# A change to a kernel

A Trainium2 kernel in raw Bass. Each change is traced through the code before it is run; then its result is given, and at the end why.

## The inputs

The reference program's inputs, by name, type and shape:

~~~text
L0_attn_hidden_states: float32 [1, 2048, 512]
L0_attn_Wqkv: float32 [512, 1536]
L0_attn_q_norm_w: float32 [512]
L0_attn_k_norm_w: float32 [512]
L0_attn_Wo: float32 [512, 512]
L0_ffn_W_router: float32 [8, 512]
L0_ffn_W_sgate: float32 [1, 512]
L0_ffn_Ws_gate_up: float32 [512, 2816]
L0_ffn_Ws_down: float32 [1408, 512]
L0_ffn_We_gate_up: float32 [8, 512, 704]
L0_ffn_We_down: float32 [8, 352, 512]
~~~

## The kernel

This version passes the check below. Parts that the changes do not touch are left out, as marked.

~~~python
import numpy as np
import concourse.bass as bass
from concourse import mybir
from contextlib import ExitStack
FP32 = mybir.dt.float32
FP32R = mybir.dt.float32r
ALU = mybir.AluOpType
ACT = mybir.ActivationFunctionType
P = 128
S = 2048
H = 512
NH, HD = 16, 32
KT = H // P
NB = S // P
WINDOW = 256
WB = WINDOW // P + 1
# ... lines 17 to 22 left out
E, TOP_K, I_MOE, I_SH = 8, 2, 352, 1408
NR = E + 1
# ... lines 25 to 31 left out
TILES = S * TOP_K // P + E - 1
# ... lines 33 to 35 left out
CONST_COLS = C_JOIN + NR
# ... lines 37 to 39 left out
    gu, at = part
# ... lines 41 to 50 left out
carried = {}
def attention_phase(nc, x, xT, Wqkv, q_w, k_w, Wo, trig, ident_in, masks_in, x1_dram, x1T, load_ahead):
    signals = carried["signals"] = ExitStack()
    with ExitStack() as ctx:
        def sb(name, shape, dt=FP32):
# ... lines 56 to 62 stand in the diff
        rot_a, rot_b = sb("rot_a", [P, H]), sb("rot_b", [P, H])
        squares = sb("squares", [P, H])
        kT_hi, kT_lo = sb("kT_hi", [P, KT, KEY_SLOTS, P], FP32R), sb("kT_lo", [P, KT, KEY_SLOTS, P], FP32R)
        qT_hi, qT_lo = sb("qT_hi", [P, 2, KT, P], FP32R), sb("qT_lo", [P, 2, KT, P], FP32R)
        v_ring, v_step = sb("v_ring", [P, RING, H]), sb("v_step", [P, 2, H])
        prob = sb("prob", [P, 2, 4, 2 * P])
        probT = sb("probT", [P, 2, 4, 3, P])
        wo_hi, wo_lo = sb("wo_hi", [P, KT, H], FP32R), sb("wo_lo", [P, KT, H], FP32R)
        ident = sb("ident", [P, P])
        masks = sb("masks", [P, 3, P])
        qw_b, kw_b = sb("qw_b", [P, H]), sb("kw_b", [P, H])
        half = sb("half", [P, 1])
        x_in = sb("x_in", [P, H])
# ... lines 76 to 81 left out
        oT_hi, oT_lo = sb("oT_hi", [P, KT, P], FP32R), sb("oT_lo", [P, KT, P], FP32R)
# ... lines 83 to 94 left out
        w_loaded = [sem(f"w_loaded_{part}") for part in ("q0", "q1", "k0", "k1", "v0", "v1", "o")]
        ident_loaded, const_loaded, masks_loaded = map(sem, ("ident_loaded", "const_loaded", "masks_loaded"))
        x_loaded, xT_loaded, cs_loaded = sem("x_loaded"), sem("xT_loaded"), [sem(f"cs_loaded{i}") for i in range(2)]
        x1_stored = sem("x1_stored")
        w_hi_made, w_lo_made, cleared, one_made = map(sem, ("w_hi_made", "w_lo_made", "cleared", "one_made"))
        norm_mm, norm_made = sem("norm_mm"), sem("norm_made")
        q_mm, k_mm, v_mm, qT_mm, kT_mm = map(sem, ("q_mm", "k_mm", "v_mm", "qT_mm", "kT_mm"))
        score_mm, probT_mm, pv_mm = map(sem, ("score_mm", "probT_mm", "pv_mm"))
        rrep_mm, wo_mm, x1T_mm = map(sem, ("rrep_mm", "wo_mm", "x1T_mm"))
        xT_hi_made, q_sq, k_sq, v_made, exp_made = map(sem, ("xT_hi_made", "q_sq", "k_sq", "v_made", "exp_made"))
        probT_act, rrep_made, oT_hi_made = map(sem, ("probT_act", "rrep_made", "oT_hi_made"))
        x1T_made, qT_hi_made, kT_hi_made = map(sem, ("x1T_made", "qT_hi_made", "kT_hi_made"))
        xT_lo_made, q_weighted, k_weighted, merged, maxed = map(sem, ("xT_lo_made", "q_weighted", "k_weighted", "merged", "maxed"))
        probT_dve, rinv_made, rinv_spread, oT_made, oT_lo_made = map(sem, ("probT_dve", "rinv_made", "rinv_spread", "oT_made", "oT_lo_made"))
        res_made, bn_made, mv_made, x1_made = map(sem, ("res_made", "bn_made", "mv_made", "x1_made"))
        qT_lo_made, kT_lo_made = map(sem, ("qT_lo_made", "kT_lo_made"))
        early_masked = sem("early_masked")
        q_var, k_var, q_rms, k_rms, q_cs, k_cs = map(sem, ("q_var", "k_var", "q_rms", "k_rms", "q_cs", "k_cs"))
        q_part, k_part, q_rot, k_rot = map(sem, ("q_part", "k_part", "q_rot", "k_rot"))
        own_made, v_step_made = sem("own_made"), sem("v_step_made")
        ln_var, ln_rstd, kT_copied = map(sem, ("ln_var", "ln_rstd", "kT_copied"))
# ... lines 116 to 122 stand in the diff
        def projected(a, c):
            return proj_ps[:, 0, :] if a else (score_ps[:, 0, :], score_ps[:, 1, :], oT_ps[:, 0, :])[c]
        def out_ps(b):
            return oT_ps if b == NB - 1 else proj_ps
# ... lines 127 to 132 left out
        def rotate_cos(queue, engine, a, c, temp_a, scaled, weighted, part):
# ... lines 134 to 137 left out
            engine.tensor_tensor(temp_a.rearrange("p (h d) -> p h d", d=HD), heads, cos, ALU.mult).then_inc(part, 1)
        def rotate_sin(queue, engine, a, c, temp_a, temp_b, part, rotated):
# ... lines 140 to 142 left out
            lo, hi = slice(0, HD // 2), slice(HD // 2, HD)
            engine.tensor_tensor(b[:, :, lo], heads[:, :, hi], sin[:, :, lo].to_broadcast([P, NH, HD // 2]), ALU.mult).then_inc(part, 1)
            engine.tensor_tensor(b[:, :, hi], heads[:, :, lo], sin[:, :, hi].to_broadcast([P, NH, HD // 2]), ALU.mult).then_inc(part, 1)
            wait(queue, part, 3 * (a + 1))
            engine.tensor_tensor(heads, temp_a.rearrange("p (h d) -> p h d", d=HD), b, ALU.add).then_inc(rotated, 1)
        def sync_program(sp, beside):
            def load_xT(b):
                sp.dma_start(xT_in[:, :, :], xT.rearrange("(k p) t -> p k t", p=P)[:, :, b * P:(b + 1) * P]).then_inc(xT_loaded, 16)
            def load_trig(b):
# ... lines 152 to 158 stand in the diff
                    load_wqkv(c, i)
            for i in range(2):
                load_wqkv(2, i)
            sp.dma_start(masks[:, :, :], masks_in).then_inc(masks_loaded, 16)
            sp.dma_start(wo_raw, Wo.rearrange("(k p) n -> p k n", p=P)).then_inc(w_loaded[6], 16)
# ... lines 164 to 166 left out
            for s in range(0, NB + 2):
# ... lines 168 to 175 left out
                if has(s - 1):
                    wait(sp, res_made, s - 1)
                    sp.dma_start(x_in[:, :], x[(s - 1) * P:s * P, :]).then_inc(x_loaded, 16)
                if has(s - 2):
                    wait(sp, x1_made, s - 1)
                    sp.dma_start(x1_dram[(s - 2) * P:(s - 1) * P, :], x1[:, s % 2, :]).then_inc(x1_stored, 16)
                    if s < NB + 1:
                        wait(sp, x1_stored, 16 * (s - 1))
# ... lines 184 to 241 left out
                    copy_keys(s)
                beside(s, g)
# ... lines 244 to 250 stand in the diff
                nc.scalar.copy(wo_hi[:, k, :], wo_raw[:, k, :]).then_inc(w_hi_made, 1)
            def exps(s, g, pair):
                wait(act, maxed, 2 * (4 * s + g) + pair + 1)
                seen = slice(0, 2 * P if s else P)
                for h in (2 * pair, 2 * pair + 1):
                    head = 4 * g + h
                    nc.scalar.activation(prob[:, g % 2, h, seen], score_ps[:, h, seen], ACT.Exp, bias=nbias[:, s % 2, head:head + 1], scale=1.0,
                                         accum_out=rsum[:, s % 2, head:head + 1]).then_inc(exp_made, 1)
            def probT_out(n):
                wait(act, probT_mm, 2 * n + 2)
                wait(act, pv_mm, n - 1)
                nc.scalar.copy(probT[:, n % 2, 2:4, 0:2, :], probT_ps[1][:, 0, :].rearrange("p (h w t) -> p h w t", h=2, w=2)).then_inc(probT_act, 1)
            def split_xT(b):
                wait(act, xT_loaded, 16 * (b + 1))
                wait(act, v_mm, b - 1)
                nc.scalar.copy(xT_hi[:, b % 2, :, :], xT_in[:, :, :]).then_inc(xT_hi_made, 1)
            def square(a, c, weighted, squared):
                if a:
                    wait(act, weighted, a + 1)
                else:
                    wait(act, (q_mm, k_mm)[c], 1)
                nc.scalar.activation(squares[:, :], projected(a, c), ACT.Square, accum_out=ssq[:, c:c + 1]).then_inc(squared, 1)
            def take_q(a):
                wait(act, qT_mm, a + 1)
                nc.scalar.copy(qT_hi[:, a % 2, :, :], tiled(turned_ps[:, 0, :])).then_inc(qT_hi_made, 1)
            def take_k(a):
                wait(act, kT_mm, a + 1)
                nc.scalar.copy(kT_hi[:, :, key_slot(a % RING), :], tiled(keys_ps(a)[:, 0, :])).then_inc(kT_hi_made, 1)
            def take_v(a):
                wait(act, v_mm, a + 1)
# ... lines 281 to 284 left out
                nc.scalar.copy(v_ring[:, a % RING, :], projected(a, 2)).then_inc(v_made, 1)
# ... lines 286 to 307 left out
            for s, g in steps():
# ... lines 309 to 311 left out
                if g == 2 and has(s - 1):
                    wait(act, oT_made, s)
                    nc.scalar.copy(oT_hi[:, :, :], tiled(oT[:, :])).then_inc(oT_hi_made, 1)
# ... lines 315 to 318 left out
                if g == 1 and has(s - 1):
                    wait(act, rrep_mm, s)
                    wait(act, oT_lo_made, s - 1)
                    nc.scalar.copy(oT[:, :], turned_ps[:, 0, :]).then_inc(rrep_made, 1)
                if g == 0 and has(s - 3):
                    wait(act, x1T_mm, s - 2)
                    nc.scalar.copy(x1T[:, :, (s - 3) * P:(s - 2) * P], tiled(turned_ps[:, 0, :])).then_inc(x1T_made, 1)
# ... lines 326 to 338 left out
                if g == 2 and has(a):
                    take_v(a)
# ... lines 341 to 347 stand in the diff
                dve.wait_ge(w_hi_made, 6 + k + 1)
                nc.vector.tensor_tensor(wo_lo[:, k, :], wo_raw[:, k, :], wo_hi[:, k, :].bitcast(FP32), ALU.subtract).then_inc(w_lo_made, 1)
            def masked_max(s, g, pair):
                done = 2 * (4 * s + g) + pair + 1
                heads = slice(2 * pair, 2 * pair + 2)
                wait(dve, score_mm, done)
                both = [P, 2, P]
                if s < 2:
                    nc.vector.tensor_tensor(score_ps[:, heads, 0:P], score_ps[:, heads, 2 * P:3 * P], early.unsqueeze(1).to_broadcast(both), ALU.add).then_inc(early_masked, 1)
                    wait(dve, early_masked, done)
                else:
                    nc.vector.copy_predicated(score_ps[:, heads, 0:P], own.unsqueeze(1).to_broadcast(both), score_ps[:, heads, 2 * P:3 * P]).then_inc(merged, 1)
                    wait(dve, merged, done - 16)
                seen = slice(0, 2 * P if s else P)
# ... lines 362 to 366 left out
            def weigh(a, c, w_b, mm, weighted):
# ... lines 368 to 371 left out
                nc.vector.tensor_tensor(qk[:, c, :], projected(a, c), w_b[:, :], ALU.mult).then_inc(weighted, 1)
# ... lines 373 to 404 left out
            for s, g in steps():
# ... lines 406 to 416 left out
                if g == 0 and has(s - 1):
# ... lines 418 to 420 left out
                    nc.vector.tensor_copy(spread[:, :].rearrange("p (h d) -> p h d", d=HD), rinv[:, :].unsqueeze(2).to_broadcast([P, NH, HD])).then_inc(rinv_spread, 1)
                if g == 0 and has(s - 2):
                    wait(dve, res_made, s - 1)
# ... lines 424 to 426 left out
                if g == 1 and has(s - 2):
                    wait(dve, ln_rstd, s - 1)
                    wait(dve, x1_stored, 16 * (s - 3))
                    wait(dve, x1T_mm, s - 3)
                    nc.vector.tensor_scalar(x1[:, s % 2, :], res[:, :], mv[:, 0:1], rstd[:, 0:1], ALU.subtract, ALU.mult).then_inc(x1_made, 1)
                if g == 2 and has(s - 1):
                    wait(dve, oT_hi_made, s)
                    nc.vector.tensor_tensor(oT_lo[:, :, :], tiled(oT[:, :]), oT_hi[:, :, :].bitcast(FP32), ALU.subtract).then_inc(oT_lo_made, 1)
# ... lines 435 to 438 left out
                if g == 0 and has(a):
                    weigh(a, 0, qw_b, q_mm, q_weighted)
# ... lines 441 to 443 left out
                if g == 1 and has(a):
                    weigh(a, 1, kw_b, k_mm, k_weighted)
# ... lines 446 to 449 left out
                if g == 3 and has(s - 1):
                    wait(dve, wo_mm, s)
                    wait(dve, x1_made, s - 1)
                    wait(dve, x_loaded, 16 * s)
# ... lines 454 to 467 stand in the diff
                    last = nc.tensor.transpose(out[:, 0, k * P:(k + 1) * P], src[:, k * P:(k + 1) * P], ident[:, :])
                return last
            def scores(s, g):
                j = s % RING
                seen = slice(window(j), window(j) + WB)
                for turn in range(3):
                    for h in range(4):
                        rows = slice(HD * h, HD * h + HD)
                        q = (qT_lo if turn == 2 else qT_hi)[rows, s % 2, g, :]
                        k = (kT_lo if turn == 0 else kT_hi)[rows, g, seen, :]
                        if turn == 0:
                            wait(pe, exp_made, NH * s + 4 * g - 3 + h)
                        last = nc.tensor.matmul(score_ps[:, h, 0:WB * P], q, k, start=(turn == 0), stop=(turn == 2))
                        if turn == 2 and h % 2:
                            last.then_inc(score_mm, 1)
            def prob_transposes(n):
                for pair in range(2):
                    wait(pe, exp_made, 4 * n + 2 * pair + 2)
                    wait(pe, probT_act if pair else probT_dve, n)
                    for h in range(2):
                        for w in range(2):
                            at = (2 * h + w) * P
                            last = nc.tensor.transpose(probT_ps[pair][:, 0, at:at + P], prob[:, n % 2, 2 * pair + h, w * P:(w + 1) * P], ident[:, :])
                    last.then_inc(probT_mm, 1)
            def values(n):
                s, g = divmod(n, 4)
                if g == 0:
                    wait(pe, v_made, s + 1)
                    wait(pe, v_step_made, s + 1)
                    wait(pe, oT_made, s)
                wait(pe, probT_dve, n + 1)
                wait(pe, probT_act, n + 1)
                wait(pe, own_made, 2 * n + 2)
                for w, v in enumerate((v_ring[:, (s - 2) % RING, :], v_ring[:, (s - 1) % RING, :], v_step[:, s % 2, :])):
                    for h in range(4):
                        head = 4 * g + h
                        last = nc.tensor.matmul(oT_ps[HD * h:HD * h + HD, 0, g * P:(g + 1) * P], v[:, head * HD:(head + 1) * HD],
                                                probT[:, n % 2, h, w, :], start=(w == 0), stop=(w == WB - 1))
                last.then_inc(pv_mm, 1)
            def turned_taken(s, g):
                if g == 0:
                    wait(pe, x1T_made, min(s - 2, NB))
                elif g == 1:
                    wait(pe, rrep_made, min(s, NB))
                elif g == 2:
# ... lines 513 to 515 left out
            pe.wait_ge(one_made, 1)
            pe.wait_ge(const_loaded, 16 * 2)
            nc.tensor.matmul(score_ps[:, 3, :], one_row, norm_w[:, 0, :], start=True, stop=True)
# ... lines 519 to 533 stand in the diff
                behind = has(n // 4)
                if has(s):
                    if g == 0:
# ... lines 537 to 548 left out
                part, done = [], None
                if g == 0 and has(a):
                    wait(pe, xT_lo_made, a + 1)
                    if a > 1:
                        wait(pe, v_made, a)
# ... lines 554 to 572 stand in the diff
                if behind and has((s - 3, s - 1, a, a)[g]):
                    wait(pe, probT_dve, n + 1)
                if g == 0 and has(s - 3):
# ... lines 576 to 583 left out
                if g == 3 and has(a):
                    wait(pe, k_rot, a + 1)
                    turned(qk[:, 1, :]).then_inc(kT_mm, 1)
                if part:
                    project(*part, range(KT // 2, KT)).then_inc(done, 1)
                if has((n - 1) // 4):
# ... lines 590 to 596 stand in the diff
    cos, sin = np.cos(freqs), np.sin(freqs)
    trig = np.stack([np.concatenate([cos, cos], 1), np.concatenate([-sin, sin], 1)], 1).astype(np.float32)
    lane = np.arange(P)
    own = lane[None, :] <= lane[:, None]
    masks = np.stack([own, own.T, np.where(own, 0.0, NEG)], 1).astype(np.float32)
    tables = np.zeros((P, CONST_COLS), np.float32)
    tables[:, C_IDENT:C_IDENT + P] = np.eye(P)
    tables[:, C_BEFORE:C_BEFORE + P] = lane[:, None] < lane[None, :]
    tables[:, C_IOTA:C_IOTA + P] = lane[None, :]
    tables[:, C_TOKEN:C_STEP] = np.arange(NB + 1)[None, :] * P + lane[:, None]
    tables[:, C_STEP:C_STEP + TILES] = np.arange(TILES)[None, :] * P
    tables[:, C_JOIN:C_JOIN + NR] = lane[:, None] % (P // KT) == np.arange(NR)[None, :]
    return trig, tables, masks
def ffn_phase(nc, W_router_gate, Ws_gu, Ws_down, We_gu, We_down, ident_in, index_in, x1_dram, factor_dram, x1T, gu_raw, gu_loaded, out):
    TN = 512
# ... lines 612 to 614 left out
    HK = KT // 2
    GU = 2 * I_MOE
    DK = (I_MOE + P - 1) // P
    DN = [min(P, I_MOE - u * P) for u in range(DK)]
    PAIRS = TOP_K * NB
    RAW, HALVES = 3, 3
    ROUTE_AT, PREFIX_AT, INDEX_AT, FIRST_TILE_AT, SUMS_AT, STATS_AT = 3, 5, 9, 12, 37, 40
    LAST = NB - 1
    sum_dram = nc.dram_tensor("sum_dram", (S + P, H), FP32, kind="Internal").ap()
    def order():
        stages, waiting = [], []
        for n in range(NU):
            for kind, m in (("gate", n), ("up", n), ("down", n - 1)):
                if m >= 0:
                    stages.append((kind, m))
                if n == FIRST_TILE_AT - 2 and kind == "gate":
                    stages.append(("ready", 0))
                if n == FIRST_TILE_AT - 1:
                    if kind == "gate":
                        stages.append(("ready", 1))
                    elif kind == "up":
# ... lines 636 to 638 left out
                        waiting = [(stage, i) for i in range(TILES) for stage in ("turn", "expert")]
                elif waiting:
                    stages.append(waiting.pop(0))
# ... lines 642 to 663 stand in the diff
        xe_hi, xe_lo = sb("xe_hi", [P, KT, P], FP32R), sb("xe_lo", [P, KT, P], FP32R)
        eT_hi, eT_lo = sb("eT_hi", [P, DK * P], FP32R), sb("eT_lo", [P, DK * P], FP32R)
        e_silu, e_h = sb("e_silu", [P, I_MOE]), sb("e_h", [P, DK * P])
        rows = sb("rows", [P, 4, H])
        ones = sb("ones", [P, P])
        logits = sb("logits", [P, NB, NR])
        top, top_at, top_f = sb("top", [P, NB, 8]), sb("top_at", [P, NB, 8], mybir.dt.uint32), sb("top_f", [P, NB, TOP_K])
        hit, chosen = sb("hit", [P, TOP_K, NB, E]), sb("chosen", [P, NB, E])
        red, shared = sb("red", [P, 2, NB]), sb("shared", [P, NB])
        before = sb("before", [P, 2, NB, E])
        count_a, count_b = sb("count_a", [P, 8 + NB, E]), sb("count_b", [P, 8 + NB, E])
        tile_a, tile_b = sb("tile_a", [P, 4 + E]), sb("tile_b", [P, 4 + E])
# ... lines 676 to 697 left out
        placed = scratch[:, 0:PAIRS * E].rearrange("p (t b e) -> p t b e", t=TOP_K, e=E)
        def bank(name):
            return ctx.enter_context(nc.psum_tensor(name, [P, TN], FP32))
        down_ps = [bank(f"down_ps{i}") for i in range(BT)]
        e_gate_ps, up_ps, e_up_ps, gate_ps = bank("e_gate_ps"), bank("up_ps"), bank("e_up_ps"), bank("gate_ps")
        raw_loaded = [gu_loaded, sem("raw_loaded1"), sem("raw_loaded2")]
        wd_loaded = [sem(f"wd_loaded{i}") for i in range(2)]
        router_loaded, tables_loaded, index_loaded = map(sem, ("router_loaded", "tables_loaded", "index_loaded"))
# ... lines 706 to 708 left out
        xe_loaded = [sem(f"xe_loaded{s}") for s in range(2)]
        stored = sem("stored")
        x_hi_made, x_lo_made = sem("x_hi_made"), sem("x_lo_made")
# ... lines 712 to 718 stand in the diff
        e_silu_made, e_h_made, hT_mm, hT_hi_made, hT_lo_made = map(sem, ("e_silu_made", "e_h_made", "hT_mm", "hT_hi_made", "hT_lo_made"))
        ed_hi_made, ed_lo_made, ed_mm, row_made = map(sem, ("ed_hi_made", "ed_lo_made", "ed_mm", "row_made"))
        evacuated, last_added = sem("evacuated"), sem("last_added")
        gate_taken, up_taken = sem("gate_taken"), sem("up_taken")
        y_bn, y_mv, y_var, y_rstd, y_shift, y_normed, pool_ready = map(sem, ("y_bn", "y_mv", "y_var", "y_rstd", "y_shift", "y_normed", "pool_ready"))
# ... lines 724 to 730 left out
        def y_block(b):
            return x1T[:, b % BT, b // BT * TN:(b // BT + 1) * TN]
        block = ctx.enter_context(nc.Block())
        @block.sync
        def _(sp):
# ... lines 736 to 743 left out
            def load_sums(tt):
# ... lines 745 to 748 left out
                sp.dma_start(sums[:, at:at + BT, :], sum_dram[tt * TN:(tt + 1) * TN, :].rearrange("(b p) n -> p b n", p=P)).then_inc(sum_loaded[tt], 16)
# ... lines 750 to 765 left out
            def next_expert(i):
                if i < TILES:
                    experts[i] = sp.value_load(expert_i[0:1, i:i + 1], min_val=0, max_val=E - 1)
            def beside(at):
                if at == NB - 2:
                    sp.wait_ge(v_mm, NB)
                    sp.wait_ge(kT_mm, NB)
                    load_raw(1)
                    load_wd(0)
                    load_wd(1)
                    load_raw(2)
# ... lines 777 to 785 stand in the diff
                    load_wd(2)
                    sp.wait_ge(gu_lo_made, 2)
# ... lines 788 to 791 left out
            carried["sync"](sp, beside)
# ... lines 793 to 796 left out
            sp.wait_ge(x1_stored, 16 * NB)
            begin_sums()
            for stage, n in ORDER:
# ... lines 800 to 805 left out
                if stage == "gate" and n == INDEX_AT:
                    sp.wait_ge(routed, 4)
# ... lines 808 to 829 left out
        def _(pool):
# ... lines 831 to 865 left out
            def rstd_of(blocks):
                n, done = len(blocks), len(blocks) + blocks[0]
                part = slice(blocks[0], done)
# ... lines 869 to 891 left out
        def _(act):
            def split_x(tt, k):
                if tt == 1:
                    act.wait_ge(x1_stored, 16 * NB)
                nc.scalar.copy(x_hi[tt % 2][:, k, :], x1T[:, k, tt * TN:(tt + 1) * TN]).then_inc(x_hi_made, 1)
            def split_gu(n):
                act.wait_ge(raw_loaded[n % RAW], 32 * (n // RAW + 1))
                if n >= 2:
                    act.wait_ge(up_mm, n - 1)
                nc.scalar.copy(gu_hi[:, n % 2, :, :], raw(n)).then_inc(gu_hi_made, 1)
# ... lines 902 to 917 left out
            def split_expert_down(i):
# ... lines 919 to 922 left out
                nc.scalar.copy(ed_hi[:, 0:DK - 1, :], src[:, 0:DK - 1, :]).then_inc(ed_hi_made, 1)
                nc.scalar.copy(ed_hi[0:DN[-1], DK - 1, :], src[0:DN[-1], DK - 1, :]).then_inc(ed_hi_made, 1)
            def split_xe(i):
# ... lines 926 to 928 left out
                nc.scalar.copy(xe_hi[:, :, :], e_gate_ps[:, :].rearrange("p (k t) -> p k t", k=KT)).then_inc(xe_hi_made, 1)
            def split_hT(i):
# ... lines 931 to 933 left out
                nc.scalar.copy(eT_hi[:, :], e_up_ps[:, 0:DK * P]).then_inc(hT_hi_made, 1)
            def copy_row(i):
# ... lines 936 to 938 left out
                nc.scalar.activation(rows[:, 2 + i % 2, :], e_up_ps[:, :], ACT.Identity, scale=weight_of[:, i:i + 1]).then_inc(row_made, 1)
            def silu_expert(i):
# ... lines 941 to 943 left out
                nc.scalar.activation(e_silu[:, :], e_gate_ps[:, 0:I_MOE], ACT.Silu).then_inc(e_silu_made, 1)
# ... lines 945 to 947 left out
            def evacuate(b):
                act.wait_ge(down_mm, BT * (UN * (b // BT) + UN - 1) + b % BT + 1)
                act.wait_ge(x_lo_made, KT * (b // BT + 1))
                act.wait_ge(part_mm, NT)
                nc.scalar.activation(y_block(b), down_ps[b % BT][:, :], ACT.Identity, scale=shared[:, b:b + 1]).then_inc(evacuated, 1)
# ... lines 953 to 985 stand in the diff
                if at == NB and g == 0:
                    silu_of(0)
# ... lines 988 to 990 left out
                if at == NB and g == 2:
                    split_gu(2)
                    split_hidden(1)
                if at == NB and g == 3:
                    split_gu(3)
                    split_wd(2)
                if at == NB + 1 and g == 0:
                    silu_of(2)
                    split_gu(4)
# ... lines 1000 to 1004 left out
            carried["scalar"](act, beside)
            for stage, n in ORDER:
                if stage == "gate":
# ... lines 1008 to 1014 stand in the diff
                    split_hidden(n)
                if stage == "down":
                    if n + 2 < NU:
                        split_wd(n + 2)
                    if 4 <= n % UN < 4 + KT and n // UN + 1 < NT:
                        split_x(n // UN + 1, n % UN - 4)
# ... lines 1021 to 1047 left out
        def _(dve):
            steps_done = [0]
            def link(instruction):
                steps_done[0] += 1
                instruction.then_inc(route, 1)
                dve.wait_ge(route, steps_done[0])
            def split_x(tt, k):
                dve.wait_ge(x_hi_made, KT * tt + k + 1)
                cols = slice(tt * TN, (tt + 1) * TN)
                nc.vector.tensor_tensor(x_lo[tt % 2][:, k, :], x1T[:, k, cols], x_hi[tt % 2][:, k, :].bitcast(FP32), ALU.subtract).then_inc(x_lo_made, 1)
            def split_gu(n):
                dve.wait_ge(gu_hi_made, n + 1)
                nc.vector.tensor_tensor(gu_lo[:, n % 2, :, :], raw(n), gu_hi[:, n % 2, :, :].bitcast(FP32), ALU.subtract).then_inc(gu_lo_made, 1)
            def split_wd(n):
                dve.wait_ge(wd_hi_made, n + 1)
                nc.vector.tensor_tensor(wd_lo[:, n % 2, :], wd_raw[:, n % 2, :], wd_hi[:, n % 2, :].bitcast(FP32), ALU.subtract).then_inc(wd_lo_made, 1)
            def take_parts(tt):
                dve.wait_ge(part_mm, tt + 1)
                nc.vector.tensor_copy(logit_parts[:, tt * TN:(tt + 1) * TN], parts_ps(tt)[:, :]).then_inc(part_taken, 1)
            def router_logits():
                dve.wait_ge(logit_mm, 1)
                link(nc.vector.tensor_copy(logits[:, :, :], e_up_ps[:, 0:NB * NR].rearrange("p (b n) -> p b n", n=NR)))
                link(nc.vector.tensor_reduce(red[:, 0, :], logits[:, :, 0:E], mybir.AxisListType.X, ALU.max))
                link(nc.vector.tensor_scalar(logits[:, :, E], logits[:, :, E], -1.0, None, ALU.mult))
                link(nc.vector.tensor_tensor(logits[:, :, 0:E], logits[:, :, 0:E], red[:, 0, :].unsqueeze(2).to_broadcast([P, NB, E]), ALU.subtract))
            def router_probs():
                dve.wait_ge(exp_made, 1)
                link(nc.vector.tensor_reduce(red[:, 0, :], logits[:, :, 0:E], mybir.AxisListType.X, ALU.add))
                link(nc.vector.reciprocal(red[:, 1, :], red[:, 0, :]))
                link(nc.vector.tensor_tensor(logits[:, :, 0:E], logits[:, :, 0:E], red[:, 1, :].unsqueeze(2).to_broadcast([P, NB, E]), ALU.mult))
                link(nc.vector.tensor_scalar(red[:, 0, :], logits[:, :, E], 1.0, None, ALU.add))
                link(nc.vector.reciprocal(shared[:, :], red[:, 0, :]))
            def router_top():
                for b in range(NB):
                    last = nc.vector.max(top[:, b, :], logits[:, b, 0:E])
                link(last)
                for b in range(NB):
                    last = nc.vector.max_index(top_at[:, b, :], top[:, b, :], logits[:, b, 0:E])
                link(last)
            def router_hits():
                dve.wait_ge(tables_loaded, 16)
                dve.wait_ge(index_loaded, 16)
                link(nc.vector.tensor_copy(top_f[:, :, :], top_at[:, :, 0:TOP_K]))
                for t in range(TOP_K):
                    last = nc.vector.tensor_tensor(hit[:, t, :, :], top_f[:, :, t:t + 1].to_broadcast([P, NB, E]),
# ... lines 1093 to 1095 left out
            def take_before():
                dve.wait_ge(before_mm, 1)
                nc.vector.tensor_copy(before[:, :, :, :], e_gate_ps[:, 0:2 * NB * E].rearrange("p (a b e) -> p a b e", a=2, e=E)).then_inc(before_taken, 1)
# ... lines 1099 to 1117 left out
            def place_tokens():
                first = tile_b[:, 3:3 + E].unsqueeze(1).to_broadcast([P, NB, E])
# ... lines 1120 to 1127 left out
            def onehot_rows(t):
                part, both = slice(t * NB, (t + 1) * NB), [P, NB, TILES]
# ... lines 1130 to 1169 left out
            def lower_expert(i, half):
                dve.wait_ge(e_hi_made, 2 * i + half + 1)
                part = slice(half * HK, (half + 1) * HK)
                nc.vector.tensor_tensor(e_lo[:, part, :], raw_half(i, half), e_hi[:, part, :].bitcast(FP32), ALU.subtract).then_inc(e_lo_made, 1)
            def lower_expert_down(i):
                dve.wait_ge(ed_hi_made, 2 * (i + 1))
                src = ed_raw[:, :].rearrange("p (u n) -> p u n", n=H)
                nc.vector.tensor_tensor(ed_lo[:, 0:DK - 1, :], src[:, 0:DK - 1, :], ed_hi[:, 0:DK - 1, :].bitcast(FP32), ALU.subtract).then_inc(ed_lo_made, 1)
                last = slice(0, DN[-1])
                nc.vector.tensor_tensor(ed_lo[last, DK - 1, :], src[last, DK - 1, :], ed_hi[last, DK - 1, :].bitcast(FP32), ALU.subtract).then_inc(ed_lo_made, 1)
# ... lines 1180 to 1185 left out
            def multiply_expert(i):
                dve.wait_ge(e_up_mm, i + 1)
                dve.wait_ge(e_silu_made, i + 1)
                if i:
# ... lines 1190 to 1204 stand in the diff
                    split_wd(1)
                if at == NB and g == 0:
                    multiply(0)
                    split_hidden(0)
                if at == NB and g == 2:
                    multiply(1)
                    split_gu(2)
                    split_hidden(1)
                if at == NB + 1 and g == 0:
                    split_gu(3)
# ... lines 1215 to 1278 left out
        def _(pe):
            def router_parts(tt):
                pe.wait_ge(router_loaded, 16)
                pe.wait_ge(x1T_made, BT * (tt + 1))
                if tt == 0:
                    pe.wait_ge(res_made, NB)
                elif tt < NT - 1:
                    pe.wait_ge(part_taken, tt)
                for k in range(KT):
                    lanes = slice(k * (P // KT), (k + 1) * (P // KT))
                    last = nc.tensor.matmul(parts_ps(tt)[lanes, :], r_wide[:, k, :], x1T[:, k, tt * TN:(tt + 1) * TN], start=True, stop=True)
                last.then_inc(part_mm, 1)
            def join_logits():
                pe.wait_ge(part_taken, NT)
                pe.wait_ge(tables_loaded, 16)
                for b in range(NB):
                    last = nc.tensor.matmul(e_up_ps[:, b * NR:(b + 1) * NR], logit_parts[:, b * P:(b + 1) * P], join, start=True, stop=True)
                last.then_inc(logit_mm, 1)
            def count_before():
# ... lines 1298 to 1301 left out
                nc.tensor.matmul(e_gate_ps[:, NB * E:2 * NB * E], ones[:, :], taken, start=True, stop=True).then_inc(before_mm, 1)
            def index_tokens():
                pe.wait_ge(route, 1)
                pe.wait_ge(onehots_made, 1)
                for i in range(PAIRS):
                    row = onehot_row[i // NB][:, i % NB, :, :].rearrange("p a n -> p (a n)")
                    last = nc.tensor.matmul(e_up_ps[:, 0:2 * TILES], onehot_lane[:, i, :], row, start=(i == 0), stop=(i == PAIRS - 1))
                last.then_inc(index_mm, 1)
            def three_by_k(o, n, part, done):
                tt = n // UN
                for k in range(KT):
                    pe.wait_ge(x_lo_made, KT * tt + k + 1)
                    nc.tensor.matmul(o, gu_lo[:, n % 2, k, part], x_hi[tt % 2][:, k, :], start=(k == 0), stop=False)
                    nc.tensor.matmul(o, gu_hi[:, n % 2, k, part], x_lo[tt % 2][:, k, :], start=False, stop=False)
                    last = nc.tensor.matmul(o, gu_hi[:, n % 2, k, part], x_hi[tt % 2][:, k, :], start=False, stop=(k == KT - 1))
# ... lines 1317 to 1324 stand in the diff
            def up(n):
                if n == 0:
                    pe.wait_ge(gate_taken, 1)
                elif n == 1:
                    pe.wait_ge(probT_act, GROUPS * NB)
                else:
                    pe.wait_ge(h_made, n)
                three_by_k((up_ps if n else gate_ps)[:, :], n, slice(UNIT, 2 * UNIT), up_mm)
            def down(n):
# ... lines 1334 to 1336 left out
                for i in range(BT):
# ... lines 1338 to 1343 left out
                    nc.tensor.matmul(down_ps[i][:, :], hh, wd_hi[:, n % 2, :], start=False, stop=(u == UN - 1)).then_inc(down_mm, 1)
            def transpose_h(i):
                pe.wait_ge(e_h_made, i + 1)
                for u in range(DK):
                    last = nc.tensor.transpose(e_up_ps[:, u * P:(u + 1) * P], e_h[:, u * P:(u + 1) * P], ident2)
                last.then_inc(hT_mm, 1)
            def transpose_xe(i):
# ... lines 1351 to 1355 left out
                for k in range(KT):
                    last = nc.tensor.transpose(e_gate_ps[:, k * P:(k + 1) * P], rows[:, i % 2, k * P:(k + 1) * P], ident2)
                last.then_inc(xeT_mm, 1)
            def expert_down(i):
                pe.wait_ge(hT_lo_made, i + 1)
                pe.wait_ge(ed_lo_made, 2 * (i + 1))
                for u in range(DK):
# ... lines 1363 to 1366 left out
                    last = nc.tensor.matmul(e_up_ps[:, :], hh, dh, start=False, stop=(u == DK - 1))
                last.then_inc(ed_mm, 1)
            def expert_part(i, o, cols, done):
                for k in range(KT):
                    pe.wait_ge(e_lo_made, 2 * i + k // HK + 1)
                    xh, xl = xe_hi[:, k, :], xe_lo[:, k, :]
                    nc.tensor.matmul(o, xh, e_lo[:, k, cols], start=(k == 0), stop=False)
                    nc.tensor.matmul(o, xl, e_hi[:, k, cols], start=False, stop=False)
                    last = nc.tensor.matmul(o, xh, e_hi[:, k, cols], start=False, stop=(k == KT - 1))
                last.then_inc(done, 1)
            def expert_gate_up(i):
                pe.wait_ge(xe_lo_made, i + 1)
                expert_part(i, e_gate_ps[:, 0:I_MOE], slice(0, I_MOE), e_gate_mm)
                if i:
                    pe.wait_ge(row_made, i)
                else:
# ... lines 1383 to 1396 stand in the diff
                if (at, g) == (LAST + 1, 1):
                    down(0)
                if (at, g) == (LAST + 2, 0):
                    gate(2)
                    router_parts(0)
                    up(2)
                    router_parts(1)
                if (at, g) == (LAST + 3, 0):
# ... lines 1405 to 1407 left out
            carried["tensor"](pe, between, beside)
            for stage, n in ORDER:
                if stage == "gate":
# ... lines 1411 to 1431 left out
def kernel(L0_attn_hidden_states, L0_attn_Wqkv, L0_attn_q_norm_w, L0_attn_k_norm_w, L0_attn_Wo,
# ... lines 1433 to 1451 left out
    with nc.sbuf_tensor("x1T", [P, KT, S], FP32) as x1T, nc.sbuf_tensor("gu_raw", [P, KT // 2, 2 * CW], FP32) as gu_raw, \
# ... lines 1453 to 1460 left out
~~~

## The check

Each version is built for the chip and then run in the instruction-level simulator with its race detector on. The run must end, and the outputs must be finite and agree with the reference within bounds. A version can fail by a data race, a semaphore race, a deadlock, NaN or inf, wrong values, a read of memory that it has not written, or a refusal by the build. The simulator fills memory that was never written with NaN and refuses most reads of bytes that still belong to an earlier tile. The race detector takes semaphore waits and drains, with what follows from them, as order. Queue order serves between TensorE's matmuls and transposes, except in the row-tile case below; on another engine it does not order a compute instruction's write after an earlier compute instruction's read, whatever the distance. It also counts as data races, when nothing orders them, two engines on one PSUM bank and 32-partition quadrant, reads included; two matmuls from different row tiles of one tiling mode into one bank and quadrant; and two Pool instructions in which different Q7 cores both read or both write the same 16 partitions, the cores being counted from each operand's start partition. A wait on an engine's compute instruction covers its earlier compute instructions. Most reads of SBUF or PSUM bytes last written under another tensor's name are refused, padding included.

## Change 1, to the kernel above

~~~diff
--- before.py
+++ after.py
@@ -56,7 +56,7 @@
             return ctx.enter_context(nc.sbuf_tensor(name, shape, dt))
         def sem(name):
             return signals.enter_context(nc.semaphore(name))
-        wqkv_hi, wqkv_lo = sb("wqkv_hi", [P, KT, 3 * H], FP32R), sb("wqkv_lo", [P, KT, 3 * H], FP32R)
+        wqkv_hi, wqkv_lo = sb("wqkv_hi", [P, 3, KT, H], FP32R), sb("wqkv_lo", [P, 3, KT, H], FP32R)
         xT_hi, xT_lo = sb("xT_hi", [P, 2, KT, P], FP32R), sb("xT_lo", [P, 2, KT, P], FP32R)
         xT_in = sb("xT_in", [P, KT, P])
         qk = sb("qk", [P, 2, H])
@@ -116,7 +116,7 @@
         own = masks[:, 0, :].bitcast(mybir.dt.int32)
         own_T, early = masks[:, 1, :], masks[:, 2, :]
         staged = x1T[:, :, :].rearrange("p k s -> p (k s)")
-        wqkv_raw = staged[:, 0:KT * 3 * H].rearrange("p (k n) -> p k n", k=KT)
+        wqkv_raw = staged[:, 0:KT * 3 * H].rearrange("p (c k n) -> p c k n", c=3, k=KT)
         wo_raw = staged[:, KT * 3 * H:].rearrange("p (k n) -> p k n", k=KT)
         def tiled(ap):
             return ap.rearrange("p (k t) -> p k t", k=KT)
@@ -152,7 +152,7 @@
                 sp.dma_start(cs[:, b % 2, :, :], trig[b * P:(b + 1) * P, :, :]).then_inc(cs_loaded[b % 2], 16)
             def load_wqkv(c, i):
                 rows, cols = slice(i * H // 2, (i + 1) * H // 2), slice(c * H, (c + 1) * H)
-                sp.dma_start(wqkv_raw[:, 2 * i:2 * i + 2, cols], Wqkv[rows, cols].rearrange("(k p) n -> p k n", p=P)).then_inc(w_loaded[2 * c + i], 16)
+                sp.dma_start(wqkv_raw[:, c, 2 * i:2 * i + 2, :], Wqkv[rows, cols].rearrange("(k p) n -> p k n", p=P)).then_inc(w_loaded[2 * c + i], 16)
             load_xT(0)
             for c in range(2):
                 for i in range(2):
@@ -244,7 +244,7 @@
         def scalar_program(act, beside):
             def split_wqkv(c, i):
                 act.wait_ge(w_loaded[2 * c + i], 16)
-                part = (slice(None), slice(2 * i, 2 * i + 2), slice(c * H, (c + 1) * H))
+                part = (slice(None), c, slice(2 * i, 2 * i + 2), slice(None))
                 nc.scalar.copy(wqkv_hi[part], wqkv_raw[part]).then_inc(w_hi_made, 1)
             def split_wo(k):
                 act.wait_ge(w_loaded[6], 16)
@@ -341,7 +341,7 @@
                 beside(s, g)
         def vector_program(dve, beside):
             def split_wqkv(c, i):
-                part = (slice(None), slice(2 * i, 2 * i + 2), slice(c * H, (c + 1) * H))
+                part = (slice(None), c, slice(2 * i, 2 * i + 2), slice(None))
                 dve.wait_ge(w_hi_made, 2 * c + i + 1)
                 nc.vector.tensor_tensor(wqkv_lo[part], wqkv_raw[part], wqkv_hi[part].bitcast(FP32), ALU.subtract).then_inc(w_lo_made, 1)
             def split_wo(k):
@@ -454,14 +454,13 @@
                     nc.vector.tensor_tensor(res[:, :], out_ps(s - 1)[:, 0, :], x_in[:, :], ALU.add).then_inc(res_made, 1)
                 beside(s, g)
         def tensor_program(pe, between, beside):
-            def project(l_hi, l_lo, w_hi, w_lo, c, out, chunks, first=False):
-                cols = slice(c * H, (c + 1) * H)
+            def project(l_hi, l_lo, w_hi, w_lo, out, chunks, first=None):
                 for k in chunks:
-                    if first:
-                        pe.wait_ge(w_lo_made, 2 * c + k // 2 + 1)
-                    nc.tensor.matmul(out, l_hi[:, k, :], w_lo[:, k, cols], start=(k == 0), stop=False)
-                    nc.tensor.matmul(out, l_hi[:, k, :], w_hi[:, k, cols], start=False, stop=False)
-                    last = nc.tensor.matmul(out, l_lo[:, k, :], w_hi[:, k, cols], start=False, stop=(k == KT - 1))
+                    if first is not None:
+                        pe.wait_ge(w_lo_made, 2 * first + k // 2 + 1)
+                    nc.tensor.matmul(out, l_hi[:, k, :], w_lo[:, k, :], start=(k == 0), stop=False)
+                    nc.tensor.matmul(out, l_hi[:, k, :], w_hi[:, k, :], start=False, stop=False)
+                    last = nc.tensor.matmul(out, l_lo[:, k, :], w_hi[:, k, :], start=False, stop=(k == KT - 1))
                 return last
             def turned(src, out=turned_ps):
                 for k in range(KT):
@@ -519,15 +518,15 @@
             nc.tensor.matmul(proj_ps[:, 0, :], one_row, norm_w[:, 1, :], start=True, stop=True).then_inc(norm_mm, 1)
             x_hi, x_lo = xT_hi[:, 0, :, :], xT_lo[:, 0, :, :]
             pe.wait_ge(xT_lo_made, 1)
-            project(x_hi, x_lo, wqkv_hi, wqkv_lo, 0, projected(0, 0), range(KT), True).then_inc(q_mm, 1)
-            project(x_hi, x_lo, wqkv_hi, wqkv_lo, 1, projected(0, 1), range(KT), True).then_inc(k_mm, 1)
+            project(x_hi, x_lo, wqkv_hi[:, 0, :, :], wqkv_lo[:, 0, :, :], projected(0, 0), range(KT), 0).then_inc(q_mm, 1)
+            project(x_hi, x_lo, wqkv_hi[:, 1, :, :], wqkv_lo[:, 1, :, :], projected(0, 1), range(KT), 1).then_inc(k_mm, 1)
             pe.wait_ge(ident_loaded, 16)
             pe.wait_ge(q_rot, 1)
             turned(qk[:, 0, :]).then_inc(qT_mm, 1)
-            project(x_hi, x_lo, wqkv_hi, wqkv_lo, 2, projected(0, 2), range(KT // 2), True)
+            project(x_hi, x_lo, wqkv_hi[:, 2, :, :], wqkv_lo[:, 2, :, :], projected(0, 2), range(KT // 2), 2)
             pe.wait_ge(k_rot, 1)
             turned(qk[:, 1, :], keys_ps(0)).then_inc(kT_mm, 1)
-            project(x_hi, x_lo, wqkv_hi, wqkv_lo, 2, projected(0, 2), range(KT // 2, KT), True).then_inc(v_mm, 1)
+            project(x_hi, x_lo, wqkv_hi[:, 2, :, :], wqkv_lo[:, 2, :, :], projected(0, 2), range(KT // 2, KT), 2).then_inc(v_mm, 1)
             for s, g in steps():
                 a, n = s + 1, 4 * s + g - 1
                 x_hi, x_lo = xT_hi[:, a % 2, :, :], xT_lo[:, a % 2, :, :]
@@ -554,19 +553,19 @@
                     else:
                         wait(pe, norm_made, 2)
                     wait(pe, res_made, s - 1)
-                    part, done = (x_hi, x_lo, wqkv_hi, wqkv_lo, 0, projected(a, 0)), q_mm
+                    part, done = (x_hi, x_lo, wqkv_hi[:, 0, :, :], wqkv_lo[:, 0, :, :], projected(a, 0)), q_mm
                 if g == 1 and has(a):
                     wait(pe, q_sq, a + 1)
-                    part, done = (x_hi, x_lo, wqkv_hi, wqkv_lo, 1, projected(a, 1)), k_mm
+                    part, done = (x_hi, x_lo, wqkv_hi[:, 1, :, :], wqkv_lo[:, 1, :, :], projected(a, 1)), k_mm
                 if g == 2 and has(a):
                     wait(pe, k_sq, min(a + 1, NB))
-                    part, done = (x_hi, x_lo, wqkv_hi, wqkv_lo, 2, projected(a, 2)), v_mm
+                    part, done = (x_hi, x_lo, wqkv_hi[:, 2, :, :], wqkv_lo[:, 2, :, :], projected(a, 2)), v_mm
                 if g == 3 and has(s - 1):
                     wait(pe, v_made, min(a + 1, NB))
                     wait(pe, oT_lo_made, s)
                     if s == 1:
                         wait(pe, w_lo_made, 6 + KT)
-                    part, done = (oT_hi, oT_lo, wo_hi, wo_lo, 0, out_ps(s - 1)[:, 0, :]), wo_mm
+                    part, done = (oT_hi, oT_lo, wo_hi, wo_lo, out_ps(s - 1)[:, 0, :]), wo_mm
                 between(s, g)
                 if part:
                     project(*part, range(KT // 2))
@@ -590,7 +589,7 @@
                     values(n - 1)
                 beside(s, g)
         carried.update(sync=sync_program, gpsimd=gpsimd_program, scalar=scalar_program, vector=vector_program, tensor=tensor_program,
-                       v_mm=v_mm, kT_mm=kT_mm, res_made=res_made, probT_act=probT_act, x1_stored=x1_stored, x1T_made=x1T_made, oT_made=oT_made)
+                       v_mm=v_mm, kT_mm=kT_mm, res_made=res_made, probT_act=probT_act, x1_stored=x1_stored, x1T_made=x1T_made, oT_made=oT_made, exp_made=exp_made)
 def constants():
     inv_freq = (np.float32(1.0) / np.float32(THETA) ** (np.arange(0, HD, 2, dtype=np.float32) / np.float32(HD))).astype(np.float32)
     freqs = np.arange(S, dtype=np.float32)[:, None] * inv_freq[None, :]
@@ -642,22 +641,23 @@
         return stages + waiting + [("down", NU - 1)]
     ORDER = order()
     ORDER = ORDER[ORDER.index(("gate", ROUTE_AT)):]
-    v_mm, kT_mm, res_made, probT_act, x1_stored, x1T_made = (carried[n] for n in ("v_mm", "kT_mm", "res_made", "probT_act", "x1_stored", "x1T_made"))
+    v_mm, kT_mm, res_made, probT_act, x1_stored, x1T_made, exp_made = (carried[n] for n in ("v_mm", "kT_mm", "res_made", "probT_act", "x1_stored", "x1T_made", "exp_made"))
     with carried["signals"], ExitStack() as ctx:
         def sb(name, shape, dt=FP32):
             return ctx.enter_context(nc.sbuf_tensor(name, shape, dt))
         def sem(name):
             return ctx.enter_context(nc.semaphore(name))
         x_hi, x_lo = [sb("x_hi0", [P, KT, TN], FP32R)], [sb("x_lo0", [P, KT, TN], FP32R)]
+        wd_hi, wd_lo = sb("wd_hi", [P, 2, H], FP32R), sb("wd_lo", [P, 2, H], FP32R)
         gu_hi, gu_lo = sb("gu_hi", [P, 2, KT, CW], FP32R), sb("gu_lo", [P, 2, KT, CW], FP32R)
-        wd_hi, wd_lo = sb("wd_hi", [P, 2, H], FP32R), sb("wd_lo", [P, 2, H], FP32R)
         h_hi, h_lo = sb("h_hi", [P, 2, TN], FP32R), sb("h_lo", [P, 2, TN], FP32R)
         raw_ring = sb("raw_ring", [P, RAW - 1, KT, CW])
         wd_raw = sb("wd_raw", [P, 2, H])
         silu, hidden = sb("silu", [P, TN]), sb("hidden", [P, TN])
+        gate_one = sb("gate_one", [P, TN])
         r_wide = sb("r_wide", [P, KT, P // KT])
+        index8 = sb("index8", [P, E])
         tables = sb("tables", [P, CONST_COLS])
-        index8 = sb("index8", [P, E])
         e_raw, ed_raw = sb("e_raw", [P, HALVES * HK * GU]), sb("ed_raw", [P, DK * H])
         e_hi, e_lo = sb("e_hi", [P, KT, GU], FP32R), sb("e_lo", [P, KT, GU], FP32R)
         ed_hi, ed_lo = sb("ed_hi", [P, DK, H], FP32R), sb("ed_lo", [P, DK, H], FP32R)
@@ -712,7 +712,7 @@
         gu_hi_made, gu_lo_made, wd_hi_made, wd_lo_made = map(sem, ("gu_hi_made", "gu_lo_made", "wd_hi_made", "wd_lo_made"))
         gate_mm, up_mm, down_mm = map(sem, ("gate_mm", "up_mm", "down_mm"))
         silu_made, h_made, h_hi_made, h_lo_made = map(sem, ("silu_made", "h_made", "h_hi_made", "h_lo_made"))
-        part_mm, part_taken, r_cleared, logit_mm, exp_made, route, before_mm, index_mm, routed = map(sem, ("part_mm", "part_taken", "r_cleared", "logit_mm", "router_exp_made", "route", "before_mm", "index_mm", "routed"))
+        part_mm, part_taken, r_cleared, logit_mm, r_exp_made, route, before_mm, index_mm, routed = map(sem, ("part_mm", "part_taken", "r_cleared", "logit_mm", "router_exp_made", "route", "before_mm", "index_mm", "routed"))
         chosen_made, before_taken, onehots_made = map(sem, ("chosen_made", "before_taken", "onehots_made"))
         xeT_mm, xe_hi_made, xe_lo_made = map(sem, ("xeT_mm", "xe_hi_made", "xe_lo_made"))
         e_hi_made, e_lo_made, e_gate_mm, e_up_mm = map(sem, ("e_hi_made", "e_lo_made", "e_gate_mm", "e_up_mm"))
@@ -777,9 +777,10 @@
                 if at == NB - 1:
                     sp.wait_ge(r_cleared, 1)
                     sp.dma_start(r_wide[:, :, 0:NR], W_router_gate.rearrange("(k p) n -> p k n", p=P)).then_inc(router_loaded, 16)
-                    sp.dma_start(tables[:, :], ident_in).then_inc(tables_loaded, 16)
                     sp.dma_start(index8[:, :], index_in).then_inc(index_loaded, 16)
                 if at == NB:
+                    sp.wait_ge(exp_made, NH * NB)
+                    sp.dma_start(tables[:, :], ident_in).then_inc(tables_loaded, 16)
                     sp.wait_ge(gu_lo_made, 1)
                     load_raw(3)
                     sp.wait_ge(wd_lo_made, 1)
@@ -953,33 +954,36 @@
             def take_parts(tt):
                 act.wait_ge(part_mm, tt + 1)
                 nc.scalar.copy(logit_parts[:, tt * TN:(tt + 1) * TN], parts_ps(tt)[:, :]).then_inc(part_taken, 1)
-            def take_gate():
-                act.wait_ge(gate_mm, 1)
-                nc.scalar.copy(silu[:, :], gate_ps[:, :]).then_inc(gate_taken, 1)
+            def take_gate(n):
+                act.wait_ge(gate_mm, n + 1)
+                nc.scalar.copy((gate_one if n else silu)[:, :], gate_ps[:, :]).then_inc(gate_taken, 1)
             def take_up():
                 act.wait_ge(up_mm, 1)
                 nc.scalar.copy(hidden[:, :], gate_ps[:, :]).then_inc(up_taken, 1)
             def silu_of(n):
+                if n < 2:
+                    act.wait_ge(gate_taken, n + 1)
+                else:
+                    act.wait_ge(gate_mm, n + 1)
                 if n:
-                    act.wait_ge(gate_mm, n + 1)
                     act.wait_ge(h_made, n)
-                else:
-                    act.wait_ge(gate_taken, 1)
-                nc.scalar.activation(silu[:, :], gate_ps[:, :] if n else silu[:, :], ACT.Silu).then_inc(silu_made, 1)
+                nc.scalar.activation(silu[:, :], (silu, gate_one)[n][:, :] if n < 2 else gate_ps[:, :], ACT.Silu).then_inc(silu_made, 1)
             def beside(at, g):
-                if at == NB - 2 and g == 2:
+                if at == NB - 2 and g == 1:
                     split_x(0, 0)
                     split_x(0, 1)
+                if at == NB - 2 and g == 2:
+                    split_x(0, 2)
                 if at == NB - 2 and g == 3:
-                    split_x(0, 2)
                     split_x(0, 3)
+                    split_gu(0)
                 if at == NB - 1 and g == 0:
-                    split_gu(0)
+                    take_gate(0)
+                    split_gu(1)
                 if at == NB - 1 and g == 1:
-                    take_gate()
-                    split_gu(1)
+                    take_up()
                 if at == NB - 1 and g == 2:
-                    take_up()
+                    take_gate(1)
                 if at == NB - 1 and g == 3:
                     split_wd(0)
                     split_wd(1)
@@ -1008,7 +1012,7 @@
                     silu_of(n)
                     if n == ROUTE_AT:
                         act.wait_ge(route, 4)
-                        nc.scalar.activation(logits[:, :, :], logits[:, :, :], ACT.Exp).then_inc(exp_made, 1)
+                        nc.scalar.activation(logits[:, :, :], logits[:, :, :], ACT.Exp).then_inc(r_exp_made, 1)
                 if stage == "up":
                     if n + 2 < NU:
                         split_gu(n + 2)
@@ -1190,15 +1194,15 @@
                     dve.wait_ge(hT_mm, i)
                 nc.vector.tensor_tensor(e_h[:, 0:I_MOE], e_silu[:, :], e_up_ps[:, 0:I_MOE], ALU.mult).then_inc(e_h_made, 1)
             def beside(at, g):
-                if at == NB - 2 and g == 2:
+                if at == NB - 2 and g == 1:
                     split_x(0, 0)
                     split_x(0, 1)
+                if at == NB - 2 and g == 2:
+                    split_x(0, 2)
                 if at == NB - 2 and g == 3:
-                    split_x(0, 2)
                     split_x(0, 3)
+                    split_gu(0)
                 if at == NB - 1 and g == 0:
-                    split_gu(0)
-                if at == NB - 1 and g == 1:
                     split_gu(1)
                 if at == NB - 1 and g == 3:
                     split_wd(0)
@@ -1317,8 +1321,12 @@
                 last.then_inc(done, 1)
             def gate(n):
                 pe.wait_ge(gu_lo_made, n + 1)
-                if n < 2:
-                    pe.wait_ge(res_made, LAST - 1 + n)
+                if n == 0:
+                    pe.wait_ge(res_made, LAST - 1)
+                elif n == 1:
+                    pe.wait_ge(up_taken, 1)
+                elif n == 2:
+                    pe.wait_ge(res_made, LAST)
                 else:
                     pe.wait_ge(silu_made, n)
                 three_by_k(gate_ps[:, :], n, slice(0, UNIT), gate_mm)
@@ -1383,14 +1391,14 @@
                     pe.wait_ge(routed, 4)
                 expert_part(i, e_up_ps[:, 0:I_MOE], slice(I_MOE, GU), e_up_mm)
             def between(at, g):
+                if (at, g) == (LAST, 0):
+                    gate(0)
                 if (at, g) == (LAST, 1):
-                    gate(0)
+                    up(0)
                 if (at, g) == (LAST, 2):
-                    up(0)
+                    gate(1)
                 if (at, g) == (LAST, 3):
-                    pe.wait_ge(up_taken, 1)
-                if (at, g) == (LAST + 1, 0):
-                    gate(1)
+                    pe.wait_ge(gate_taken, 2)
                 if (at, g) == (LAST + 1, 1):
                     up(1)
             def beside(at, g):
~~~

### Trace

1. Hunks, in order.
- wqkv_hi and wqkv_lo become [P, 3, KT, H], and wqkv_raw becomes "p (c k n)". Loads, splits and `project` index by c.
- `first` becomes an index.
- exp_made is added to `carried` and unpacked in ffn_phase.
- wd_hi and wd_lo move ahead of gu_hi. gate_one is added, and index8 goes before tables.
- The router semaphore's Python name becomes r_exp_made.
- The tables DMA moves to at == NB behind `sp.wait_ge(exp_made, NH * NB)`.
- take_gate, silu_of and beside on Act, beside on DVE, and gate and between on PE are all moved earlier.
- The router Exp now increments r_exp_made.

2. Layout. Each c part of wqkv is 4*512*4 = 8192 bytes. If the stacks allocate in order from one base, wqkv_hi has q at 0, k at 8192 and v at 16384. wqkv_lo has q at 24576, k at 32768 and v at 40960. The size is unchanged. In `project`, w_hi[:, k, :] of the c slice is the same [P, 512] weight as before. `first` = 0 passes `is not None`, so q still waits for w_lo_made 1 and 2. For Wo, wo_hi[:, k, :] covers the former columns 0:512. This hunk closes.

3. Overlays of early writes.
- x_hi0 takes 0 to 8192 (q of wqkv_hi). Act writes k = 0, 1 at (14, 1). Have the q matmuls of a = 15 finished? Act at g == 1 runs `wait(act, rrep_mm, s)`. By `turned_taken` the turned_ps use at g = 1 is the rrep one, so PE issues it in step (14, 1), after both q halves of (14, 0). The Trainium skill's TensorE page says matmuls complete in program order, which covers q.
- x_lo0 takes 8192 to 16384 (k of wqkv_hi). DVE at (14, 1) first runs `weigh(a, 1, kw_b, k_mm, k_weighted)`, which reads the k projection; its wait is left out, but k_mm is its argument.
- With CW = 256, gu_hi and gu_lo fall on q and k of wqkv_lo, written from (14, 3), after those matmuls. wd_hi and wd_lo fall on v of wqkv_hi, written at (15, 3), after take_v's v_mm wait.

4. gate_one and the shifted names. silu covers qk[:, 1]. Act writes it after gate_mm 1, and PE issues gate(0) after the last kT transposes. gate_one falls on rot_b. It is written after gate_mm 2, and PE had waited for k_rot 16 in (14, 3). r_wide moves from rot_b onto squares; the Pool lines that clear it are left out. The last Square precedes k_rot through the variance chain. tables is about 449 columns, 1796 bytes, and starts near 68128, so it can run past squares into kT_hi at 69632. The new wait for exp_made 256 follows every score matmul through maxed and score_mm, so that overlap closes. Growth is 2048 bytes, and the total cannot be formed from the printed lines.

5. PSUM use of gate_ps. Its handover waits indicate that it shares a bank with proj_ps. gate(0) waits for res_made 14, the read of block 13. up(0) waits for gate_taken 1, and gate(1) for up_taken 1. At (15, 3) PE waits for gate_taken 2 before Wo of block 14 writes proj_ps. gate(2) waits for res_made 15, the read of that block; block 15 uses oT_ps. Each reuse follows its reader. silu_of(1) reads gate_one after gate_taken 2 and h_made 1.

6. Could the earlier gate stall the queues for ever? gate(0) at (15, 0) needs gu_lo_made 1, from DVE (14, 3), and res_made 14, whose inputs come from (14, 3) and earlier. Act's take_gate(0) ends (15, 0), and PE's up(0) is in (15, 1). take_up ends Act's (15, 1), before gate(1) in (15, 2). take_gate(1) ends (15, 2), before PE's wait in (15, 3). SP's exp_made 256 comes at at == NB, and DVE's (15, 3) needs only the x_in load of block 14, issued at SP's s = 15. No cycle appears.

7. The rename. In ffn_phase `exp_made` used to name the semaphore "router_exp_made". Now `exp_made` is unpacked from carried, and the router's is r_exp_made. Users of the old name: the diff changes Act's line to `nc.scalar.activation(logits[:, :, :], logits[:, :, :], ACT.Exp).then_inc(r_exp_made, 1)`. DVE's `router_probs` still begins with `dve.wait_ge(exp_made, 1)`, and no hunk touches it. That closure now resolves to attention's semaphore, which reached 1 at the first exp of block 0 and stands at 256 by the route.

8. Consequence. After that satisfied wait, DVE runs `tensor_reduce(red[:, 0, :], logits[:, :, 0:E], ..., ALU.add)` and later writes logits in place. Act waits for `route, 4`, the last link of router_logits, and only then reads and writes logits. DVE's own link after that step returns at the same route 4. Does some other wait order Exp before the reduce? `silu_made` 4 belongs to silu_of(3), issued before Exp on Act, so it does not cover Exp. A gu_hi_made wait from Act's following up stage would cover it, if such a DVE call stands between. The calls to router_probs are left out, so that is not settled. No printed line waits for r_exp_made. The engines are independent, and the Trainium skill's architecture page calls unsynced access to the same memory a real hazard. Exp and the reduce both touch logits with nothing printed between them.

9. Weighing. Layout, overlays, bank handovers and queue order close, with r_wide over squares the least visible. The stale `dve.wait_ge(exp_made, 1)` removes the one printed order between Act's in-place Exp and DVE's reads of logits. The detector should report that race before wrong values are compared. Only an unseen intervening wait could hide it. The forecast is a data race on logits.

Verdict before the run: it fails with a data race (chance of passing: 10 in 100).

### Result

The version failed with a data race.

~~~text
RaceCondition: Single-core race (core 0)
READ(logits) without proper synchronization with prior op WRITE(logits) which is Activation instruction #506, but this READ is only synchronized with Activation instructions through #504.
Prior Instruction I-4163 : ACT Activation wait:S[route]>=4 out=[dt.float32@logits_set:[[144, 128], [1, 144]]] in=[dt.float32@logits_set:[[144, 128], [1, 144]], 0, 1, 0] func=ActivationFunctionType.Exp  update:S[router_exp_made]++1
Current Instruction I-6892 : DVE TensorReduce wait:S[exp_made]>=1 out=[dt.float32@red_set:[[32, 128], [1, 16]]] in=[dt.float32@logits_set:[[144, 128], [9, 16], [1, 8]]] op=AluOpType.add axis=AxisListType.X  update:S[route]++1
~~~

## Trying a fix

Steps 7 and 8 found this fault. The message's WRITE(logits) is Act's Exp, instruction #506, which updates S[router_exp_made]; the READ is the TensorReduce of `router_probs`, waiting for S[exp_made]>=1 and covered only through #504. DVE must wait for r_exp_made.

~~~diff
--- before.py
+++ after.py
@@ -1076,5 +1076,5 @@
                 link(nc.vector.tensor_tensor(logits[:, :, 0:E], logits[:, :, 0:E], red[:, 0, :].unsqueeze(2).to_broadcast([P, NB, E]), ALU.subtract))
             def router_probs():
-                dve.wait_ge(exp_made, 1)
+                dve.wait_ge(r_exp_made, 1)
                 link(nc.vector.tensor_reduce(red[:, 0, :], logits[:, :, 0:E], mybir.AxisListType.X, ALU.add))
                 link(nc.vector.reciprocal(red[:, 1, :], red[:, 0, :]))
~~~

With `dve.wait_ge(r_exp_made, 1)` the reduce follows Act's Exp, and the later in-place writes of logits follow it too. Exp waits only for `route, 4`, which DVE reaches before `router_probs`, so no cycle arises. No other printed ffn_phase line needs the old name. The risk is a second fault that the first hid: r_wide over squares, the tables load over kT_hi, or the space total, though the build passed and the attention part ran before this message. Chance of passing: 88 in 100.

The patched version passed the check.

The run confirms the named cause. The one-line patch cures the fault: DVE again waits for the router's Exp, and nothing of the change is given up. "Exp waits only for `route, 4`" holds for the instruction, but on Act it also stands behind `silu_of(n)`, which waits for `gate_mm` and `h_made`. That DVE reaches `router_probs` after the fourth link rests on left-out calls. The patched version was not run on a chip.

## Why change 1 failed

The deciding rule comes from the check: the detector takes semaphore waits and drains, with what follows from them, as order, so a read on one engine needs such order after a write on another. Before the change `exp_made` in `ffn_phase` was the router's own semaphore, and the same line gave that order.

A chip would be open to harm too (not run): the skill's architecture page says the engines synchronize only through semaphores. DVE could sum logits before Exp or during it.

The trace in hindsight. The forecast was right. Step 7 decided it by listing the printed users of the old name; step 8 followed the stale wait to the pair the message names.

Step 8 left open whether a `gu_hi_made` wait stood between. The message closes that, since DVE's synchronization stopped short of the Exp.

Two statements do not match the diff, and neither bears on the forecast. Step 1 counts `silu_of` among the parts moved earlier, but only its waits and its source change. Step 6 says that `take_gate(0)` ends Act's (15, 0), but `split_gu(1)` follows it there. Step 3's "CW = 256" and step 5's bank sharing were inferred, since the lines defining them are left out. Step 6's "needs only the x_in load of block 14" also went beyond print, because the waits inside Act's `split_wd` are left out.

The patched version's pass bears out, for the simulator, what steps 3 to 6 concluded about overlays, bank handovers and queue order. It also shows that the space, whose total step 4 left open, suffices.

To carry over. When a change gives an existing name to a different semaphore, check every increment and wait that uses the name, including closures outside the hunks. A wait orders only what comes before the increments it counts, so a wait that a different semaphore satisfies says nothing about the access that the old one covered when the increments it counts come before that access.
